# A change to a kernel

A Trainium2 kernel in raw Bass. Each change is traced through the code before it is run; then its result is given, and at the end why.

## The inputs

From the reference program:

~~~python
kernel_name = 'mk_adaln_d2_jaxref_r4_7f5164'
~~~

The reference program's inputs, by name, type and shape:

~~~text
L0_attn_x: float32 [8, 512, 256]
L0_attn_ln_g: float32 [256]
L0_attn_ln_b: float32 [256]
L0_attn_W_hidden: float32 [256, 1024]
L0_attn_b_hidden: float32 [1024]
L0_attn_W_qk: float32 [256, 512]
L0_attn_b_qk: float32 [512]
L0_attn_os_gamma: float32 [2, 512]
L0_attn_os_beta: float32 [2, 512]
L0_attn_W_out: float32 [512, 256]
L0_attn_b_out: float32 [256]
L0_ffn_router_w: float32 [8, 256]
L0_ffn_router_bias: float32 [8]
L0_ffn_sw1: float32 [256, 512]
L0_ffn_sw3: float32 [256, 512]
L0_ffn_sw2: float32 [512, 256]
L0_ffn_ew1: float32 [8, 256, 256]
L0_ffn_ew2: float32 [8, 256, 256]
L0_c: float32 [8, 256]
L0_wmod: float32 [256, 1536]
L1_attn_W_in: float32 [256, 1024]
L1_attn_conv_w: float32 [4, 1, 512]
L1_attn_conv_b: float32 [512]
L1_attn_W_x: float32 [512, 96]
L1_attn_W_dt: float32 [64, 512]
L1_attn_b_dt: float32 [512]
L1_attn_A_log: float32 [512, 16]
L1_attn_D: float32 [512]
L1_attn_W_out: float32 [512, 256]
L1_ffn_w1_w: float32 [1024, 256]
L1_ffn_w1_s: float32 [1024]
L1_ffn_w2_w: float32 [1024, 256]
L1_ffn_w2_s: float32 [1024]
L1_ffn_h1_w: float32 [1024, 1024]
L1_ffn_h1_s: float32 [1024]
L1_ffn_h2_w: float32 [1024, 1024]
L1_ffn_h2_s: float32 [1024]
L1_ffn_w3_w: float32 [256, 1024]
L1_ffn_w3_s: float32 [256]
L1_c: float32 [8, 256]
L1_wmod: float32 [256, 1536]
~~~

## The kernel

This version passes the check below. Parts that the changes do not touch are left out, as marked.

~~~python
from contextlib import ExitStack
import concourse.bass as bass
from concourse import mybir
F32 = mybir.dt.float32
U32 = mybir.dt.uint32
ALU = mybir.AluOpType
ACT = mybir.ActivationFunctionType
AX = mybir.AxisListType
P = 128
class Signal:
    def __init__(self, sem, per_batch):
        self.sem, self.per = sem, per_batch
    def at(self, b, k):
        return self.sem, b * self.per + k
    def all(self, b):
        return self.sem, (b + 1) * self.per
# ... lines 17 to 19 left out
    def sem(self, use):
        return self.sems[use % len(self.sems)]
    def all(self, use):
        return self.sem(use), (use // len(self.sems) + 1) * self.per
# ... lines 24 to 37 left out
def adaln_kernel(nc, ins, out, counts):
    pe, act, dve, pool, sp = nc.tensor, nc.scalar, nc.vector, nc.gpsimd, nc.sync
    B, S, D = ins["L0_attn_x"].shape
    TT, KD = S // P, D // P
# ... lines 42 to 44 left out
    E, _, HR = ins["L0_ffn_ew1"].shape
    KR = HR // P
    INTER = ins["L1_attn_W_in"].shape[1] // 2
    KI = INTER // P
    NST = ins["L1_attn_A_log"].shape[1]
    DTR = ins["L1_attn_W_dt"].shape[0]
    KC = ins["L1_attn_conv_w"].shape[1]
    PAD = KC - 1
    DH = ins["w1_T"].shape[1]
# ... lines 54 to 60 stand in the diff
    SA, CA, GA, SB_, CB, GB = range(NMOD)
    def scratch(name, shape):
# ... lines 63 to 68 stand in the diff
        return weights.rearrange("(k p) n -> p k n", p=P)
    def over_partitions(vector):
        return vector.partition_broadcast(P)
    x_in_v, x_mid_v, out_v = map(token_tiles, (ins["L0_attn_x"], x_mid, out))
    with ExitStack() as top:
        def signal(name, per_batch=1):
            return Signal(top.enter_context(nc.semaphore(name)), per_batch)
        def buffer_signal(name, buffers, per_use=16):
            return BufferSignal([top.enter_context(nc.semaphore(f"{name}{i}")) for i in range(buffers)], per_use)
        def sb_in(stack):
            return lambda name, shape, dt=F32: stack.enter_context(nc.sbuf_tensor(name, shape, dt))
        keep = sb_in(top)
        banks = [top.enter_context(nc.psum_tensor(f"bank{i}", [P, 512], F32)) for i in range(8)]
        ident = keep("ident", [P, P])
        minus_half = keep("minus_half", [P, TT])
        mod_T = keep("mod_T", [P, 2, B, NMOD * KD])
        w_in = keep("w_in", [P, KD, 2 * INTER])
        w_x = keep("w_x", [P, KI, NBC])
        w_dt = keep("w_dt", [DTR, INTER])
        w_out = keep("w_out", [P, KI, D])
        conv_w = keep("conv_w", [P, KC, KI])
        conv_b = keep("conv_b", [P, KI])
# ... lines 91 to 97 stand in the diff
            def __init__(self, name, sb):
                self.stat6 = sb(f"{name}_stat6", [P, TT, 6])
# ... lines 100 to 130 stand in the diff
            return i
        def products(out_, lhs, rhs, nk):
            for k in range(nk):
                i = pe.matmul(out_, lhs(k), rhs(k), start=(k == 0), stop=(k == nk - 1))
            return i
        def token_products(bank, n, lhs, rhs, nk):
            for j in range(2):
                t = 2 * n + j
                i = products(bank[:, j * D:(j + 1) * D], lambda k: lhs(k)[:, t * P:(t + 1) * P], rhs, nk)
            return i
        def pair_of(tile, n):
            return tile[:, 2 * n:2 * n + 2, :]
        def bank_pair(bank):
            return bank[:, :].rearrange("p (t d) -> p t d", t=2)
        def mod_col(layer, b, which, k):
            j = which * KD + k
            return mod_T[:, layer, b, j:j + 1]
        consts_made = signal("consts_made")
# ... lines 149 to 152 left out
        mod_stored = signal("mod_stored", 32)
        qk_weights_in, hid_weights_in = signal("qk_weights_in"), signal("hid_weights_in")
# ... lines 155 to 161 stand in the diff
            w_qk = sb("w_qk", [P, KD, HID])
            w_hid = sb("w_hid", [P, KD, 2 * HID])
# ... lines 164 to 167 left out
            w_up = sb("w_up", [P, E, KD, HR])
# ... lines 169 to 176 left out
            iota_e = sb("iota_e", [P, E])
            xA = [sb(f"xA{i}", [P, TT, D]) for i in range(3)]
            rowsA = [sb(f"rowsA{i}", [P, 4, D]) for i in range(3)]
            norm1, norm2, norm3 = Norm("norm1", sb), Norm("norm2", sb), Norm("norm3", sb)
# ... lines 181 to 250 left out
            def att_emptied(b, n):
                before, m = att_order[att_place[b, n] - 4]
                return ATT[m][0].at(before, ATT[m][1])
            def ffn_emptied(b, n):
                before, m = ffn_order[ffn_place[b, n] - 4]
# ... lines 256 to 259 left out
            def setup_sync():
# ... lines 261 to 286 left out
                sp.dma_start(a_neg[:, :, :], ins["L1_attn_A_log"].rearrange("(k p) n -> p k n", p=P)).then_inc(a_log_in.sem, 16)
                sp.dma_start(w_in[:, :, :], k_tiles(ins["L1_attn_W_in"])).then_inc(ssm_weights_in.sem, 16)
                sp.dma_start(w_x[:, :, :], k_tiles(ins["L1_attn_W_x"])).then_inc(ssm_weights_in.sem, 16)
                sp.dma_start(w_dt[:, :], ins["L1_attn_W_dt"]).then_inc(ssm_weights_in.sem, 16)
                sp.dma_start(w_out[:, :, :], k_tiles(ins["L1_attn_W_out"])).then_inc(ssm_weights_in.sem, 16)
                sp.dma_start(conv_w[:, :, :], ins["L1_attn_conv_w"]).then_inc(ssm_weights_in.sem, 16)
                sp.dma_start(conv_b[:, :], ins["L1_attn_conv_b"]).then_inc(ssm_weights_in.sem, 16)
                sp.dma_start(b_dt[:, :], ins["L1_attn_b_dt"]).then_inc(ssm_weights_in.sem, 16)
                sp.dma_start(d_skip[:, :], ins["L1_attn_D"]).then_inc(ssm_weights_in.sem, 16)
                for j, name in enumerate(("w1_s", "w2_s", "h1_s", "h2_s")):
                    sp.dma_start(sc_in[:, j, :], ins[f"L1_ffn_{name}"]).then_inc(mlp_scales_in.sem, 16)
                sp.dma_start(s3_row[:, :], over_partitions(ins["L1_ffn_w3_s"])).then_inc(mlp_scales_in.sem, 16)
            MOD_STEPS = 4 + 2 * 6
            def setup_pool():
                pool.memset(ident[:, :], 0.0).then_inc(consts_made.sem, 1)
                pool.wait_ge(consts_made.sem, 1)
                pool.affine_select(out=ident[:, :], in_=ident[:, :], compare_op=ALU.not_equal, fill=1.0, base=0,
# ... lines 304 to 313 stand in the diff
            def setup_tensor():
                pe.wait_ge(consts_made.sem, 2)
                pe.wait_ge(*c_act_made.all(0))
                for l in range(2):
                    for k in range(KD):
                        o = (l * KD + k) * B
                        i = pe.transpose(banks[0][:, o:o + B], c_act[:, l, k * P:(k + 1) * P], ident[0:B, 0:B])
                i.then_inc(cT_turned.sem, 1)
                pe.wait_ge(*cT_made.all(0))
                for l in range(2):
                    pe.wait_ge(*wmod_in[l].all(0))
                    for c in range(3):
                        bank = banks[1 + 3 * l + c]
# ... lines 327 to 329 left out
                for l in range(2):
                    bank = banks[6 + l]
# ... lines 332 to 334 left out
            def setup_vector():
# ... lines 336 to 348 left out
                for which in (GA, GB):
# ... lines 350 to 359 left out
                    dve.tensor_tensor(r, sgn[:, :, :], mag[:, :, :], ALU.mult).then_inc(mod_step.sem, 1)
                    done += 6
                for l in range(2):
                    dve.wait_ge(modT_turned.sem, l + 1)
                    dve.tensor_copy(mod_T[:, l, :, :].rearrange("p b j -> p j b"),
                                    banks[6 + l][:, 0:NMOD * KD * B].rearrange("p (j b) -> p j b", b=B)).then_inc(modT_made.sem, 1)
            def decay_rates_scalar():
                act.wait_ge(a_log_in.sem, 16)
                act.activation(a_neg[:, :, :], a_neg[:, :, :], ACT.Exp).then_inc(a_exped.sem, 1)
# ... lines 369 to 374 stand in the diff
                yield x1_at(b) - 60
                if b >= 3:
# ... lines 377 to 381 left out
                sp.dma_start(rowsA[b % 3][:, 0:3, :], mod_rows[0, b, 0:3].partition_broadcast(P)).then_inc(rowsA_in.sem(b), 16)
                sp.dma_start(rowsA[b % 3][:, 3:4, :], mod_rows[0, b, GB:GB + 1].partition_broadcast(P)).then_inc(rowsA_in.sem(b), 16)
            def att_vector(b):
# ... lines 385 to 387 left out
                norm_stats(norm1, b, x)
                yield x1 - 20
                if b:
# ... lines 391 to 397 stand in the diff
                dve.tensor_tensor(h_tok[:, :, :], xhatA[:, :, :], row_of(b, CA).broadcast_to([P, TT, D]), ALU.mult
                                  ).then_inc(h_step.sem, 1)
                yield x1 - 16
                dve.wait_ge(*h_step.at(b, 1))
                dve.tensor_tensor(h_tok[:, :, :], h_tok[:, :, :], row_of(b, SA).broadcast_to([P, TT, D]), ALU.add
# ... lines 403 to 422 left out
                for d in range(KH):
                    bank = att_bank(b, 14 + d)
# ... lines 425 to 439 left out
                for n in range(2):
                    bank = att_bank(b, 18 + n)
                    hp, xp = pair_of(h_tok, n), pair_of(x, n)
# ... lines 443 to 445 left out
                    dve.tensor_tensor(hp, hp, bank_pair(bank), ALU.add).then_inc(wo_added.sem, 1)
                    dve.wait_ge(*wo_added.at(b, n + 1))
                    dve.tensor_tensor(hp, hp, row_of(b, GA).broadcast_to([P, 2, D]), ALU.mult).then_inc(wo_gated.sem, 1)
                    dve.wait_ge(*wo_gated.at(b, n + 1))
                    dve.tensor_tensor(xp, xp, hp, ALU.add).then_inc(x1_made.sem, 1)
            def att_pool(b):
                x1 = x1_at(b)
                yield x1 - 23
                norm_rstd(norm1, b)
# ... lines 455 to 461 stand in the diff
                                   ).then_inc(hb_made.sem, 1)
                for t in range(TT):
# ... lines 464 to 467 left out
                    pool.tensor_tensor(k_tok[:, t, :], k_tok[:, t, :], os_rows[:, 1, 0, :], ALU.mult).then_inc(k_scaled.sem, 1)
# ... lines 469 to 472 left out
            def att_scalar(b):
                x1 = x1_at(b)
                for k in range(KD):
                    bank = att_bank(b, k)
# ... lines 477 to 486 left out
                for j in range(2 * KH):
                    d, half = divmod(j, 2)
                    bank = att_bank(b, 6 + j)
# ... lines 490 to 497 left out
                for d in range(KH):
                    bank = att_bank(b, 14 + d)
                    yield x1 + 16.5 + 1.8 * d
                    act.wait_ge(*sim_neg.at(b, d + 1))
                    act.activation(bank[:, :], bank[:, :], ACT.Exp, bias=smax[:, d:d + 1], scale=1.0 / S,
                                   accum_out=esum[:, d:d + 1]).then_inc(sim_exp.sem, 1)
            def att_tensor(b):
                x1 = x1_at(b)
                def tile(n):
                    if att_place[b, n] >= 4:
# ... lines 508 to 514 stand in the diff
                pe.wait_ge(*nT_made.all(b))
                if b == 0:
                    pe.wait_ge(qk_weights_in.sem, 6 * 16)
                for t in range(TT):
                    yield x1 + 2 + t
                    products(tile(2 + t)[:, :], lambda k: nT[:, k, t * P:(t + 1) * P], lambda k: w_qk[:, k, :], KD
# ... lines 521 to 523 left out
                for j in range(2 * KH):
                    d, half = divmod(j, 2)
# ... lines 526 to 550 left out
            def ffn_vector(b):
# ... lines 552 to 604 left out
                for m in range(KS):
                    bank = ffn_bank(b, 4 + 2 * m)
# ... lines 607 to 612 left out
                for e in range(E):
                    for n in range(2):
                        bank = ffn_bank(b, down_tile[e] + n)
# ... lines 616 to 632 left out
            def ffn_scalar(b):
                x1 = x1_at(b)
                for k in range(KD):
                    bank = ffn_bank(b, k)
# ... lines 637 to 640 left out
                    act.activation(fT[b % 2][:, k, :], bank[:, :], ACT.Identity, bias=mod_col(0, b, SB_, k),
                                   scale=mod_col(0, b, CB, k)).then_inc(fT_made.sem, 1)
                bank = ffn_bank(b, 2)
# ... lines 644 to 647 left out
                for m in range(KS):
                    bank = ffn_bank(b, 3 + 2 * m)
# ... lines 650 to 656 left out
                for n in range(2):
                    bank = ffn_bank(b, 11 + n)
# ... lines 659 to 663 left out
                for e in range(E):
                    for m in range(KR):
                        bank = ffn_bank(b, up_tile[e] + m)
# ... lines 667 to 672 left out
                        act.activation(e_act[:, e % 2, m, :], bank[:, :], ACT.Gelu).then_inc(up_act.sem, 1)
            def ffn_tensor(b):
                x1 = x1_at(b)
                f = fT[b % 2]
                def tile(n):
                    if ffn_place[b, n] >= 4:
                        pe.wait_ge(*ffn_emptied(b, n))
                    return ffn_bank(b, n)
# ... lines 681 to 687 stand in the diff
                pe.wait_ge(*fT_made.all(b))
                if b == 0:
                    pe.wait_ge(shared_weights_in.sem, 5 * 16)
                bank = tile(2)
                for t in range(TT):
                    i = products(bank[:, t * E:(t + 1) * E], lambda k: f[:, k, t * P:(t + 1) * P], lambda k: w_router[:, k, :], KD)
# ... lines 694 to 735 left out
            sp.wait_ge(ssm_weights_in.sem, 8 * 16)
            sp.wait_ge(mlp_scales_in.sem, 5 * 16)
            nc.all_engine_barrier()
        with ExitStack() as stack:
            sb = sb_in(stack)
            normB, normM = Norm("normB", sb), Norm("normM", sb)
# ... lines 742 to 753 stand in the diff
            gate = sb("gate", [P, KI, S])
            dt = sb("dt", [P, KI, S])
            tokB = dt[:, 0:2, :].rearrange("p a (t d) -> p (a t) d", d=D)
# ... lines 757 to 763 stand in the diff
            h_w = sb("h_w", [P, HW, KF, P])
            xM = [sb(f"xM{i}", [P, TT, D]) for i in range(2)]
            gbM = [sb(f"gbM{i}", [P, D]) for i in range(2)]
            f0, f1 = sb("f0", [P, KF, S]), sb("f1", [P, KF, S])
            xhatM = f1[:, 0:2, :].rearrange("p a (t d) -> p (a t) d", d=D)
            hTM = f1[:, 2:4, :]
            silu_w = sb("silu_w", [P, 2, S])
            tokM = sb("tokM", [P, 2, D])
            xB_in, gaB_in = buffer_signal("xB_in", 2), buffer_signal("gaB_in", 2)
            pad_made = signal("pad_made")
            b_turned, hT_made = signal("b_turned", KD), signal("hT_made", KD)
            raw_done, raw_made = signal("raw_done", KI), signal("raw_made", KI)
            tap_made, h_made = signal("tap_made", KI * KC), signal("h_made", KI)
            gate_done, gate_made = signal("gate_done", KI), signal("gate_made", KI)
# ... lines 778 to 788 stand in the diff
            up1_done, up2_done, silu_made, up_made = (signal(n, KF) for n in ("up1_done", "up2_done", "silu_made", "up_made"))
            h_done, h_act = signal("h_done", 2 * KF), signal("h_act", 2 * KF)
            last_done, last_scaled, out_made = signal("last_done", 2), signal("last_scaled", 2), signal("out_made", 2)
# ... lines 792 to 824 stand in the diff
                if b:
                    pool.wait_ge(*summed.all(b - 1))
                    pool.nop(nofuse=True)
# ... lines 828 to 854 stand in the diff
                dve.wait_ge(*xB_in.all(b))
                norm_stats(normB, b, x)
                yield at0 + 5
                if b:
                    dve.wait_ge(*summed.all(b - 1))
                norm_apply(normB, b, x, xhatB)
                for c in range(KI):
                    o = cv[:, c % 2, :]
                    yield at0 + 15 + 3 * c
                    dve.wait_ge(*raw_made.at(b, c + 1))
# ... lines 865 to 871 left out
                    for tap in range(1, KC):
                        dve.wait_ge(*tap_made.at(b, c * KC + tap))
                        dve.scalar_tensor_tensor(out=o, in0=raw[:, c, tap:tap + S], scalar=conv_w[:, tap, c:c + 1], in1=o,
                                                 op0=ALU.mult, op1=ALU.add).then_inc(tap_made.sem, 1)
                for n in range(KI // 2):
                    pair = slice(2 * n, 2 * n + 2)
                    yield at0 + 40 + 4 * n
                    dve.wait_ge(*sp_ln.at(b, n + 1))
                    dve.wait_ge(*relu_made.at(b, 2 * n + 2))
                    dve.tensor_tensor(dt[:, pair, :], sp_t[:, :, 0, :], sp_t[:, :, 1, :], ALU.add).then_inc(dt_made.sem, 1)
# ... lines 882 to 925 stand in the diff
                        dve.wait_ge(*out_stored.all(b - 2))
                    dve.tensor_tensor(pair_of(xM[b % 2], n), tp, xp_, ALU.add).then_inc(xM_made.sem, 1)
            def ssm_scalar(b):
                at0 = T_B * b
# ... lines 930 to 947 stand in the diff
                    if b and c == 0:
                        act.wait_ge(*so_done.all(b - 1))
                    act.activation(hcv[:, c, :], cv[:, c % 2, :], ACT.Silu, bias=conv_b[:, c:c + 1]).then_inc(h_made.sem, 1)
# ... lines 951 to 963 stand in the diff
                        act.activation(sp_t[:, j, 0, :], bank[:, :], ACT.Abs, bias=b_dt[:, c:c + 1]).then_inc(abs_made.sem, 1)
                        act.activation(sp_t[:, j, 1, :], bank[:, :], ACT.Relu, bias=b_dt[:, c:c + 1]).then_inc(relu_made.sem, 1)
                    act.wait_ge(*abs_made.at(b, 2 * n + 2))
# ... lines 967 to 1008 stand in the diff
                    yield at0 + 12 + c
                    pe.wait_ge(*hT_made.all(b))
                    products(tile(KD + c)[:, :], lambda k: w_in[:, k, c * P:(c + 1) * P], lambda k: hT[:, k, :], KD
                             ).then_inc(raw_done.sem, 1)
                for c in range(KI):
                    yield at0 + 16 + c
                    products(tile(KD + KI + c)[:, :], lambda k: w_in[:, k, INTER + c * P:INTER + (c + 1) * P],
                             lambda k: hT[:, k, :], KD).then_inc(gate_done.sem, 1)
                yield at0 + 31
                pe.wait_ge(*h_made.all(b))
                products(tile(KD + 2 * KI)[0:NBC, :], lambda k: w_x[:, k, :], lambda k: hcv[:, k, :], KI).then_inc(xp_done.sem, 1)
                for c in range(KI):
                    yield at0 + 35 + c
# ... lines 1022 to 1039 stand in the diff
                yield T_B * b + 20
                if b == 0:
# ... lines 1042 to 1044 left out
                yield T_B * (b + 1) + 1
                if b >= 2:
                    sp.wait_ge(*g3_made.all(b - 2))
                sp.dma_start(gbM[b % 2][:, :], mod_rows[1, b, GB].partition_broadcast(P)).then_inc(gbM_in.sem(b), 16)
# ... lines 1049 to 1060 left out
            def mlp_vector(b):
                at0, x = T_B * (b + 1), xM[b % 2]
# ... lines 1063 to 1092 left out
            def mlp_scalar(b):
                at0 = T_B * (b + 1)
                for k in range(KD):
                    yield at0 + 11 + k
                    act.wait_ge(*m_turned.at(b, k + 1))
                    act.activation(hTM[:, k, :], mlp_bank(b, k)[:, :], ACT.Identity, bias=mod_col(1, b, SB_, k),
                                   scale=mod_col(1, b, CB, k)).then_inc(mT_made.sem, 1)
                for m in range(KF):
# ... lines 1101 to 1106 left out
                    if b == 0 and m == 0:
                        act.wait_ge(mlp_scales_in.sem, 5 * 16)
                    act.activation(silu_w[:, m % 2, :], mlp_bank(b, KD + 2 * m)[:, :], ACT.Silu, scale=sc_in[:, 0, m:m + 1]
                                   ).then_inc(silu_made.sem, 1)
                for i in range(2 * KF):
                    layer, m = divmod(i, KF)
                    yield pair_at(b, i // 2) + 7 + i % 2
                    act.wait_ge(*h_done.at(b, i + 1))
                    act.activation((f1, f0)[layer][:, m, :], mlp_bank(b, HID_TILE + i)[:, :], ACT.Gelu,
                                   scale=sc_in[:, 2 + layer, m:m + 1]).then_inc(h_act.sem, 1)
# ... lines 1117 to 1127 stand in the diff
                    yield at0 + 13 + 4.3 * m
                    if m == 0:
# ... lines 1130 to 1132 left out
                    products(tile(KD + 2 * m)[:, :], lambda k: w1[:, k, m * P:(m + 1) * P], lambda k: hTM[:, k, :], KD
# ... lines 1134 to 1192 left out
~~~

## The check

Each version is built for the chip and then run in the instruction-level simulator with its race detector on. The run must end, and the outputs must be finite and agree with the reference within bounds. A version can fail by a data race, a semaphore race, a deadlock, NaN or inf, wrong values, a read of memory that it has not written, or a refusal by the build. The simulator fills memory that was never written with NaN and refuses most reads of bytes that still belong to an earlier tile. The race detector takes semaphore waits and drains, with what follows from them, as order. Queue order serves between TensorE's matmuls and transposes, except in the row-tile case below; on another engine it does not order a compute instruction's write after an earlier compute instruction's read, whatever the distance. It also counts as data races, when nothing orders them, two engines on one PSUM bank and 32-partition quadrant, reads included; two matmuls from different row tiles of one tiling mode into one bank and quadrant; and two Pool instructions in which different Q7 cores both read or both write the same 16 partitions, the cores being counted from each operand's start partition. A wait on an engine's compute instruction covers its earlier compute instructions. Most reads of SBUF or PSUM bytes last written under another tensor's name are refused, padding included.

## Change 1, to the kernel above

~~~diff
--- before.py
+++ after.py
@@ -54,7 +54,7 @@
     KF = DH // P
     HC = KI // 2
     HALVES = KI // HC
-    STEPS = NST * HALVES
+    STEPS = NST * KI
     NBC = DTR + 2 * NST
     EPS = 1e-5
     NMOD = 6
@@ -63,6 +63,7 @@
         return nc.dram_tensor(name, shape, F32, kind="Internal").ap()
     mod_rows = scratch("mod_rows", (2, B, NMOD, D))
     x_mid = scratch("x_mid", (B, S, D))
+    bc_rows = scratch("bc_rows", (2, 2, NST, S))
     def token_tiles(dram):
         return dram.rearrange("b (t p) d -> b p t d", p=P)
     def k_tiles(weights):
@@ -91,7 +92,7 @@
         b_dt = keep("b_dt", [P, KI])
         d_skip = keep("d_skip", [P, KI])
         a_neg = keep("a_neg", [P, KI, NST])
-        pick = keep("pick", [NBC, 2 * NST])
+        skip_diag = keep("skip_diag", [P, KI, P])
         s3_row = keep("s3_row", [P, D])
         sc_in = keep("sc_in", [P, 4, KF])
         class Norm:
@@ -100,31 +101,28 @@
                 self.stat = sb(f"{name}_stat", [P, TT, 2])
                 self.veps = sb(f"{name}_veps", [P, TT])
                 self.rstd = sb(f"{name}_rstd", [P, TT])
-                self.halves_made = signal(f"{name}_halves_made")
-                self.stat_made = signal(f"{name}_stat_made")
-                self.veps_made = signal(f"{name}_veps_made")
+                self.step = signal(f"{name}_step", 4)
                 self.rstd_made = signal(f"{name}_rstd_made")
-                self.xhat_made = signal(f"{name}_xhat_made")
         def norm_stats(norm, b, x):
             for t in range(TT):
                 i = dve.bn_stats(norm.stat6[:, t, :], x[:, t, :])
-            i.then_inc(norm.halves_made.sem, 1)
-            dve.wait_ge(*norm.halves_made.all(b))
+            i.then_inc(norm.step.sem, 1)
+            dve.wait_ge(*norm.step.at(b, 1))
             dve.nop(nofuse=True)
             for t in range(TT):
                 i = dve.bn_aggr(norm.stat[:, t, :], norm.stat6[:, t, :])
-            i.then_inc(norm.stat_made.sem, 1)
-            dve.wait_ge(*norm.stat_made.all(b))
-            dve.tensor_scalar(norm.veps[:, :], norm.stat[:, :, 1], EPS, None, ALU.add).then_inc(norm.veps_made.sem, 1)
+            i.then_inc(norm.step.sem, 1)
+            dve.wait_ge(*norm.step.at(b, 2))
+            dve.tensor_scalar(norm.veps[:, :], norm.stat[:, :, 1], EPS, None, ALU.add).then_inc(norm.step.sem, 1)
         def norm_rstd(norm, b):
-            pool.wait_ge(*norm.veps_made.all(b))
+            pool.wait_ge(*norm.step.at(b, 3))
             pool.tensor_tensor(norm.rstd[:, :], norm.veps[:, :], minus_half[:, :], ALU.pow).then_inc(norm.rstd_made.sem, 1)
         def norm_apply(norm, b, x, xhat):
             dve.wait_ge(*norm.rstd_made.all(b))
             for t in range(TT):
                 i = dve.tensor_scalar(xhat[:, t, :], x[:, t, :], norm.stat[:, t, 0:1], norm.rstd[:, t:t + 1],
                                       ALU.subtract, ALU.mult)
-            i.then_inc(norm.xhat_made.sem, 1)
+            i.then_inc(norm.step.sem, 1)
         def turn_tokens(bank, src, k):
             for t in range(TT):
                 i = pe.transpose(bank[:, t * P:(t + 1) * P], src[:, t, k * P:(k + 1) * P], ident[:, :])
@@ -155,7 +153,7 @@
         wo_weights_in, shared_weights_in = signal("wo_weights_in"), signal("shared_weights_in")
         expert_weights_in, ssm_weights_in = signal("expert_weights_in"), signal("ssm_weights_in")
         a_log_in, a_exped, a_made = signal("a_log_in"), signal("a_exped"), signal("a_made")
-        mlp_scales_in = signal("mlp_scales_in")
+        diag_made, mlp_scales_in = signal("diag_made"), signal("mlp_scales_in")
         joined = signal("joined")
         with ExitStack() as stack:
             sb = sb_in(stack)
@@ -304,10 +302,6 @@
                                    pattern=[[-1, P]], channel_multiplier=1).then_inc(consts_made.sem, 1)
                 pool.memset(minus_half[:, :], -0.5)
                 pool.iota(iota_e[:, :], pattern=[[1, E]], base=0, channel_multiplier=0, allow_small_or_imprecise_dtypes=True)
-                pool.memset(pick[:, :], 0.0).then_inc(consts_made.sem, 1)
-                pool.wait_ge(consts_made.sem, 3)
-                pool.affine_select(out=pick[:, :], in_=pick[:, :], compare_op=ALU.not_equal, fill=1.0, base=-DTR,
-                                   pattern=[[-1, 2 * NST]], channel_multiplier=1).then_inc(consts_made.sem, 1)
             def setup_scalar():
                 act.wait_ge(*c_in.all(0))
                 act.activation(c_act[:, :, :], c_tok[:, :, :], ACT.Silu).then_inc(c_act_made.sem, 1)
@@ -369,6 +363,10 @@
             def decay_rates_vector():
                 dve.wait_ge(*a_exped.all(0))
                 dve.tensor_scalar(a_neg[:, :, :], a_neg[:, :, :], -1.0, None, ALU.mult).then_inc(a_made.sem, 1)
+                dve.wait_ge(ssm_weights_in.sem, 8 * 16)
+                for c in range(KI):
+                    i = dve.tensor_scalar(skip_diag[:, c, :], ident[:, :], d_skip[:, c:c + 1], None, ALU.mult)
+                i.then_inc(diag_made.sem, 1)
             def row_of(b, which):
                 return rowsA[b % 3][:, which:which + 1, :]
             def att_sync(b):
@@ -391,7 +389,7 @@
                     dve.wait_ge(*n_turned.all(b - 1))
                 norm_apply(norm1, b, x, xhatA)
                 yield x1 - 18
-                dve.wait_ge(*norm1.xhat_made.all(b))
+                dve.wait_ge(*norm1.step.all(b))
                 dve.wait_ge(*rowsA_in.all(b))
                 if b:
                     dve.wait_ge(*hb_made.all(b - 1))
@@ -455,7 +453,7 @@
                 yield x1 - 11
                 norm_rstd(norm2, b)
                 yield x1 - 4
-                pool.wait_ge(*norm2.xhat_made.all(b))
+                pool.wait_ge(*norm2.step.all(b))
                 if b == 0:
                     pool.wait_ge(wo_weights_in.sem, 2 * 16)
                 pool.tensor_tensor(h_tok[:, :, :], h_tok[:, :, :], bout_row[:, None, :].broadcast_to([P, TT, D]), ALU.add
@@ -508,7 +506,7 @@
                         pe.wait_ge(*att_emptied(b, n))
                     return att_bank(b, n)
                 yield x1
-                pe.wait_ge(*norm2.xhat_made.all(b))
+                pe.wait_ge(*norm2.step.all(b))
                 for k in range(KD):
                     turn_tokens(tile(k), xhatA, k).then_inc(n_turned.sem, 1)
                 yield x1 + 2
@@ -681,7 +679,7 @@
                 yield x1 + 44
                 if b == 0:
                     pe.wait_ge(modT_made.sem, 2)
-                pe.wait_ge(*norm3.xhat_made.all(b))
+                pe.wait_ge(*norm3.step.all(b))
                 for k in range(KD):
                     turn_tokens(tile(k), xhatF, k).then_inc(f_turned.sem, 1)
                 yield x1 + 46
@@ -742,12 +740,14 @@
             xB = [sb(f"xB{i}", [P, TT, D]) for i in range(2)]
             gaB = [sb(f"gaB{i}", [P, D]) for i in range(2)]
             RAW = KI * (PAD + S)
-            work = sb("work", [P, max(RAW + 6 * S, 5 * HC * S)])
+            BC, IN, WG = 4, 3, 3
+            work = sb("work", [P, max(RAW + 6 * S, (2 * BC + IN + WG) * S)])
             raw = work[:, 0:RAW].rearrange("p (c s) -> p c s", c=KI)
             cv = work[:, RAW:RAW + 2 * S].rearrange("p (c s) -> p c s", c=2)
             sp_t = work[:, RAW + 2 * S:RAW + 6 * S].rearrange("p (a b s) -> p a b s", a=2, b=2)
-            dA = work[:, 0:2 * HC * S].rearrange("p (a j s) -> p a j s", a=2, j=HC)
-            st = work[:, 2 * HC * S:5 * HC * S].rearrange("p (a j s) -> p a j s", a=3, j=HC)
+            bc = work[:, 0:2 * BC * S].rearrange("p (i w s) -> p i w s", i=BC, w=2)
+            d_in = work[:, 2 * BC * S:(2 * BC + IN) * S].rearrange("p (i s) -> p i s", i=IN)
+            w_st = work[:, (2 * BC + IN) * S:(2 * BC + IN + WG) * S].rearrange("p (i s) -> p i s", i=WG)
             xp = sb("xp", [NBC, S])
             hcv = sb("hcv", [P, KI, S])
             y = hcv
@@ -757,7 +757,6 @@
             u = sb("u", [P, KI, S])
             xhatB = u[:, 0:2, :].rearrange("p a (t d) -> p (a t) d", d=D)
             hT = u[:, 2:4, :]
-            bcb = sb("bcb", [P, 2, 2, S])
             w1, w2 = sb("w1", [P, KD, DH]), sb("w2", [P, KD, DH])
             w3 = sb("w3", [P, KF, D])
             HW = 4
@@ -778,11 +777,12 @@
             xp_done, xp_made = signal("xp_done"), signal("xp_made")
             dt_done, abs_made, relu_made = signal("dt_done", KI), signal("abs_made", KI), signal("relu_made", KI)
             sp_exp, sp_ln, dt_made, u_made = (signal(n, KI // 2) for n in ("sp_exp", "sp_ln", "dt_made", "u_made"))
-            edge_made, skip_made = signal("edge_made"), signal("skip_made", KI)
-            spread_done, spread_made = signal("spread_done", 2 * NST), signal("spread_made", 2 * NST)
-            dA_made, scanned, weighed, summed = (signal(n, STEPS) for n in ("dA_made", "scanned", "weighed", "summed"))
-            in_pool, in_dve = signal("in_pool", STEPS // 2), signal("in_dve", STEPS // 2)
-            y_gated, so_done, so_gated, xM_made = (signal(n, 2) for n in ("y_gated", "so_done", "so_gated", "xM_made"))
+            bc_stored, bc_in = buffer_signal("bc_stored", 2), buffer_signal("bc_in", BC)
+            y_begun = signal("y_begun", KI)
+            dA_made, in_made, scanned, weighed, summed = (signal(n, STEPS) for n in
+                                                          ("dA_made", "in_made", "scanned", "weighed", "summed"))
+            y_gated = signal("y_gated", KI)
+            so_done, so_gated, xM_made = (signal(n, 2) for n in ("so_done", "so_gated", "xM_made"))
             mlp_weights_in, gbM_in, g3_made = signal("mlp_weights_in"), buffer_signal("gbM_in", 2), signal("g3_made")
             h_in = buffer_signal("h_in", HW)
             m_turned, mT_made = signal("m_turned", KD), signal("mT_made", KD)
@@ -792,33 +792,55 @@
             out_stored = buffer_signal("out_stored", 2)
             SSM = [(hT_made, k + 1) for k in range(KD)] + [(raw_made, c + 1) for c in range(KI)]
             SSM += [(gate_made, c + 1) for c in range(KI)] + [(xp_made, 1)] + [(relu_made, c + 1) for c in range(KI)]
-            SPREAD = len(SSM)
-            SSM += [(spread_made, r + 1) for r in range(2 * NST)] + [(so_gated, n + 1) for n in range(2)]
+            SSM_RING = (5, 6, 7, 3, 4)
+            def ssm_bank(n):
+                return banks[SSM_RING[n % 5]]
+            def out_bank(n):
+                return banks[5 + n]
+            def y_bank(c):
+                return banks[3 + c % HC]
+            def state_bank(s):
+                return banks[5 + s % 3]
+            def step(s):
+                half, rest = divmod(s, NST * HC)
+                n, j = divmod(rest, HC)
+                return n, half * HC + j, half * NST + n
+            def step_of(use, j):
+                return use * HC + j
             MLP = [(mT_made, k + 1) for k in range(KD)]
             for m in range(KF):
                 MLP += [(silu_made, m + 1), (up_made, m + 1)]
             HID_TILE = len(MLP)
             MLP += [(h_act, i + 1) for i in range(2 * KF)] + [(last_scaled, n + 1) for n in range(2)]
-            def ssm_bank(b, n):
-                return banks[4 + (b * len(SSM) + n) % 4]
             def mlp_bank(b, n):
-                return banks[(b * len(MLP) + n) % 4]
-            def ssm_emptied(b, n):
-                before, m = divmod(b * len(SSM) + n - 4, len(SSM))
-                return SSM[m][0].at(before, SSM[m][1])
+                return banks[(b * len(MLP) + n) % 3]
             def mlp_emptied(b, n):
-                before, m = divmod(b * len(MLP) + n - 4, len(MLP))
+                before, m = divmod(b * len(MLP) + n - 3, len(MLP))
                 return MLP[m][0].at(before, MLP[m][1])
-            T_B = 275
+            T_B = 240
             FRONT = 50
+            STEP = 2.8
             def step_at(b, s):
-                return T_B * b + FRONT + 6.5 * s
+                return T_B * b + FRONT + STEP * s
             def ssm_sync(b):
                 yield T_B * b - 60
                 if b >= 2:
                     sp.wait_ge(*xM_made.all(b - 2))
                 sp.dma_start(xB[b % 2][:, :, :], x_mid_v[b]).then_inc(xB_in.sem(b), 16)
                 sp.dma_start(gaB[b % 2][:, :], mod_rows[1, b, GA].partition_broadcast(P)).then_inc(gaB_in.sem(b), 16)
+                yield T_B * b + 34
+                sp.wait_ge(*xp_made.all(b))
+                sp.dma_start(bc_rows[b % 2].rearrange("w n s -> (w n) s"), xp[DTR:NBC, :]).then_inc(bc_stored.sem(b), 16)
+                yield T_B * b + 37
+                sp.wait_ge(*bc_stored.all(b))
+                sp.wait_ge(*u_made.all(b))
+                for use in range(HALVES * NST):
+                    yield step_at(b, step_of(use - BC, HC) + 1)
+                    if use >= BC:
+                        sp.wait_ge(*weighed.at(b, step_of(use - BC, HC)))
+                    i = HALVES * NST * b + use
+                    sp.dma_start(bc[:, i % BC, :, :], bc_rows[b % 2, :, use % NST, :].partition_broadcast(P)
+                                 ).then_inc(bc_in.sem(i), 16)
             def ssm_pool(b):
                 at0 = T_B * b
                 yield at0
@@ -828,27 +850,16 @@
                 pool.memset(raw[:, :, 0:PAD], 0.0).then_inc(pad_made.sem, 1)
                 yield at0 + 3
                 norm_rstd(normB, b)
-                yield at0 + FRONT - 3
-                pool.wait_ge(*u_made.all(b))
-                pool.nop(nofuse=True)
-                pool.memset(dA[:, :, :, 0:1], 0.0).then_inc(edge_made.sem, 1)
                 for s in range(STEPS):
-                    n, half = divmod(s, HALVES)
-                    if s % 2 == 0:
-                        yield step_at(b, s) - 3.5
-                        pool.wait_ge(*spread_made.at(b, 2 * n + 1))
-                        if s >= 3:
-                            pool.wait_ge(*summed.at(b, s - 2))
-                        pool.tensor_tensor(st[:, s % 3, :, :], u[:, half * HC:(half + 1) * HC, :],
-                                           bcb[:, n % 2, 0:1, :].broadcast_to([P, HC, S]), ALU.mult).then_inc(in_pool.sem, 1)
-                    yv = y[:, half * HC:(half + 1) * HC, :]
-                    yield step_at(b, s) + 5
+                    n, c, use = step(s)
+                    i = HALVES * NST * b + use
+                    yield step_at(b, s) - 3
                     if s == 0:
-                        pool.wait_ge(*skip_made.all(b))
-                    if s >= HALVES:
-                        pool.wait_ge(*summed.at(b, s - HALVES + 1))
-                    pool.wait_ge(*weighed.at(b, s + 1))
-                    pool.tensor_tensor(yv, yv, st[:, s % 3, :, :], ALU.add).then_inc(summed.sem, 1)
+                        pool.wait_ge(*u_made.all(b))
+                    pool.wait_ge(*bc_in.all(i))
+                    if s >= IN:
+                        pool.wait_ge(*scanned.at(b, s - IN + 1))
+                    pool.tensor_tensor(d_in[:, s % IN, :], u[:, c, :], bc[:, i % BC, 0, :], ALU.mult).then_inc(in_made.sem, 1)
             def ssm_vector(b):
                 at0, x = T_B * b, xB[b % 2]
                 yield at0
@@ -882,44 +893,43 @@
                     dve.wait_ge(*dt_made.at(b, n + 1))
                     dve.wait_ge(*h_made.all(b))
                     dve.tensor_tensor(u[:, pair, :], dt[:, pair, :], hcv[:, pair, :], ALU.mult).then_inc(u_made.sem, 1)
+                def scan(s):
+                    bank = state_bank(s)
+                    dve.wait_ge(*in_made.at(b, s + 1))
+                    dve.wait_ge(*dA_made.at(b, s + 1))
+                    dve.tensor_tensor_scan(bank[:, :], bank[:, :], d_in[:, s % IN, :], 0.0, ALU.mult, ALU.add
+                                           ).then_inc(scanned.sem, 1)
+                def weigh(s):
+                    i = HALVES * NST * b + step(s)[2]
+                    dve.wait_ge(*scanned.at(b, s + 1))
+                    if s >= WG:
+                        dve.wait_ge(*summed.at(b, s - WG + 1))
+                    dve.tensor_tensor(w_st[:, s % WG, :], state_bank(s)[:, :], bc[:, i % BC, 1, :], ALU.mult
+                                      ).then_inc(weighed.sem, 1)
+                def gate_output(c):
+                    dve.wait_ge(*summed.at(b, (c // HC + 1) * HC * NST))
+                    dve.tensor_tensor(y[:, c, :], y_bank(c)[:, :], gate[:, c, :], ALU.mult).then_inc(y_gated.sem, 1)
                 for s in range(STEPS):
-                    n, half = divmod(s, HALVES)
-                    sv = st[:, s % 3, :, :]
-                    if s % 2:
-                        yield step_at(b, s) - 1
-                        if s == 1:
-                            dve.wait_ge(*u_made.all(b))
-                        dve.wait_ge(*spread_made.at(b, 2 * n + 1))
-                        if s >= 3:
-                            dve.wait_ge(*summed.at(b, s - 2))
-                        dve.tensor_tensor(sv, u[:, half * HC:(half + 1) * HC, :],
-                                          bcb[:, n % 2, 0:1, :].broadcast_to([P, HC, S]), ALU.mult).then_inc(in_dve.sem, 1)
                     yield step_at(b, s)
-                    if s == 0:
-                        dve.wait_ge(*edge_made.all(b))
-                    if s % 2:
-                        dve.wait_ge(*in_dve.at(b, s // 2 + 1))
-                    else:
-                        dve.wait_ge(*in_pool.at(b, s // 2 + 1))
-                    dve.wait_ge(*dA_made.at(b, s + 1))
-                    flat = sv.rearrange("p j s -> p (j s)")
-                    dve.tensor_tensor_scan(flat, dA[:, s % 2, :, :].rearrange("p j s -> p (j s)"), flat, 0.0, ALU.mult, ALU.add
-                                           ).then_inc(scanned.sem, 1)
-                    yield step_at(b, s) + 3
-                    dve.wait_ge(*scanned.at(b, s + 1))
-                    dve.wait_ge(*spread_made.at(b, 2 * n + 2))
-                    dve.tensor_tensor(sv, sv, bcb[:, n % 2, 1:2, :].broadcast_to([P, HC, S]), ALU.mult).then_inc(weighed.sem, 1)
-                yield step_at(b, STEPS) + 2
-                dve.wait_ge(*summed.all(b))
-                for n in range(2):
-                    pair = slice(2 * n, 2 * n + 2)
-                    dve.tensor_tensor(y[:, pair, :], y[:, pair, :], gate[:, pair, :], ALU.mult).then_inc(y_gated.sem, 1)
+                    scan(s)
+                    if s:
+                        yield step_at(b, s) + 0.6 * STEP
+                        weigh(s - 1)
+                    if s == HC * NST + 2:
+                        yield step_at(b, s) + 0.9 * STEP
+                        gate_output(0)
+                        gate_output(1)
+                yield step_at(b, STEPS)
+                weigh(STEPS - 1)
+                yield step_at(b, STEPS) + 1
+                gate_output(2)
+                gate_output(3)
                 for n in range(2):
                     tp, xp_ = pair_of(tokB, n), pair_of(x, n)
                     yield step_at(b, STEPS) + 9 + 4 * n
                     dve.wait_ge(*so_done.at(b, n + 1))
                     dve.wait_ge(*gaB_in.all(b))
-                    dve.tensor_tensor(tp, bank_pair(ssm_bank(b, len(SSM) - 2 + n)),
+                    dve.tensor_tensor(tp, bank_pair(out_bank(n)),
                                       gaB[b % 2][:, None, :].broadcast_to([P, 2, D]), ALU.mult).then_inc(so_gated.sem, 1)
                     dve.wait_ge(*so_gated.at(b, n + 1))
                     if b >= 2 and n == 0:
@@ -930,18 +940,18 @@
                 for k in range(KD):
                     yield at0 + 9 + k
                     act.wait_ge(*b_turned.at(b, k + 1))
-                    act.activation(hT[:, k, :], ssm_bank(b, k)[:, :], ACT.Identity, bias=mod_col(1, b, SA, k),
+                    act.activation(hT[:, k, :], ssm_bank(k)[:, :], ACT.Identity, bias=mod_col(1, b, SA, k),
                                    scale=mod_col(1, b, CA, k)).then_inc(hT_made.sem, 1)
                 for c in range(KI):
                     yield at0 + 13 + c
                     act.wait_ge(*raw_done.at(b, c + 1))
-                    act.activation(raw[:, c, PAD:], ssm_bank(b, KD + c)[:, :], ACT.Copy).then_inc(raw_made.sem, 1)
+                    act.activation(raw[:, c, PAD:], ssm_bank(KD + c)[:, :], ACT.Copy).then_inc(raw_made.sem, 1)
                 for c in range(KI):
                     yield at0 + 17 + c
                     act.wait_ge(*gate_done.at(b, c + 1))
                     if b and c == 0:
                         act.wait_ge(*y_gated.all(b - 1))
-                    act.activation(gate[:, c, :], ssm_bank(b, KD + KI + c)[:, :], ACT.Silu).then_inc(gate_made.sem, 1)
+                    act.activation(gate[:, c, :], ssm_bank(KD + KI + c)[:, :], ACT.Silu).then_inc(gate_made.sem, 1)
                 for c in range(KI):
                     yield at0 + 21 + 3 * c
                     act.wait_ge(*tap_made.at(b, (c + 1) * KC))
@@ -951,13 +961,13 @@
                 yield at0 + 33
                 act.wait_ge(*xp_done.all(b))
                 if b:
-                    act.wait_ge(*spread_done.all(b - 1))
-                act.activation(xp[:, :], ssm_bank(b, KD + 2 * KI)[0:NBC, :], ACT.Copy).then_inc(xp_made.sem, 1)
+                    act.wait_ge(*bc_stored.all(b - 1))
+                act.activation(xp[:, :], ssm_bank(KD + 2 * KI)[0:NBC, :], ACT.Copy).then_inc(xp_made.sem, 1)
                 for n in range(KI // 2):
                     yield at0 + 36 + 4 * n
                     for j in range(2):
                         c = 2 * n + j
-                        bank = ssm_bank(b, KD + 2 * KI + 1 + c)
+                        bank = ssm_bank(KD + 2 * KI + 1 + c)
                         act.wait_ge(*dt_done.at(b, c + 1))
                         if n and j == 0:
                             act.wait_ge(*dt_made.at(b, n))
@@ -967,42 +977,27 @@
                     act.activation(sp_t[:, :, 0, :], sp_t[:, :, 0, :], ACT.Exp, scale=-1.0).then_inc(sp_exp.sem, 1)
                     act.wait_ge(*sp_exp.at(b, n + 1))
                     act.activation(sp_t[:, :, 0, :], sp_t[:, :, 0, :], ACT.Ln, bias=1.0).then_inc(sp_ln.sem, 1)
-                yield at0 + FRONT - 3
-                act.wait_ge(*u_made.all(b))
-                for c in range(KI):
-                    act.activation(y[:, c, :], hcv[:, c, :], ACT.Copy, scale=d_skip[:, c:c + 1]).then_inc(skip_made.sem, 1)
-                def spread(n, which, freed):
-                    act.wait_ge(*spread_done.at(b, 2 * n + which + 1))
-                    if n >= 2:
-                        act.wait_ge(*freed.at(b, (n - 1) * HALVES))
-                    act.activation(bcb[:, n % 2, which, :], ssm_bank(b, SPREAD + 2 * n + which)[:, :], ACT.Copy
-                                   ).then_inc(spread_made.sem, 1)
                 for s in range(STEPS):
-                    n, half = divmod(s, HALVES)
-                    if half == 0:
-                        yield step_at(b, s) - 6
-                        spread(n, 0, scanned)
-                        yield step_at(b, s) - 5
-                        spread(n, 1, weighed)
-                    yield step_at(b, s) - 4
+                    n, c, use = step(s)
+                    yield step_at(b, s) - 1.5
                     if s == 0:
-                        act.wait_ge(*edge_made.all(b))
+                        act.wait_ge(*u_made.all(b))
                         if b == 0:
                             act.wait_ge(*a_made.all(0))
-                    if s >= 2:
-                        act.wait_ge(*scanned.at(b, s - 1))
-                    for j in range(HC):
-                        c = half * HC + j
-                        i = act.activation(dA[:, s % 2, j, 1:], dt[:, c, 1:], ACT.Exp, scale=a_neg[:, c, n:n + 1])
-                    i.then_inc(dA_made.sem, 1)
+                    if s >= 3:
+                        act.wait_ge(*weighed.at(b, s - 2))
+                    act.activation(state_bank(s)[:, :], dt[:, c, :], ACT.Exp, scale=a_neg[:, c, n:n + 1]).then_inc(dA_made.sem, 1)
             def ssm_tensor(b):
                 at0 = T_B * b
                 def tile(n):
-                    if b or n >= 4:
-                        pe.wait_ge(*ssm_emptied(b, n))
-                    return ssm_bank(b, n)
+                    if n >= 5:
+                        signal_, m = SSM[n - 5]
+                        pe.wait_ge(*signal_.at(b, m))
+                    elif b and n == 0:
+                        pe.wait_ge(*so_gated.all(b - 1))
+                    return ssm_bank(n)
                 yield at0 + 8
-                pe.wait_ge(*normB.xhat_made.all(b))
+                pe.wait_ge(*normB.step.all(b))
                 for k in range(KD):
                     turn_tokens(tile(k), xhatB, k).then_inc(b_turned.sem, 1)
                 for c in range(KI):
@@ -1022,18 +1017,26 @@
                     pe.wait_ge(*xp_made.all(b))
                     products(tile(KD + 2 * KI + 1 + c)[:, :], lambda k: w_dt[:, c * P:(c + 1) * P], lambda k: xp[0:DTR, :], 1
                              ).then_inc(dt_done.sem, 1)
-                for n in range(NST):
-                    for which in range(2):
-                        r = which * NST + n
-                        yield step_at(b, n * HALVES) - 7 + which
-                        products(tile(SPREAD + 2 * n + which)[:, :],
-                                 lambda k: pick[DTR:NBC, r:r + 1].broadcast_to([2 * NST, P]),
-                                 lambda k: xp[DTR:NBC, :], 1).then_inc(spread_done.sem, 1)
+                def begin_output(c):
+                    bank = y_bank(c)
+                    if c < HC:
+                        pe.wait_ge(*u_made.all(b))
+                    else:
+                        pe.wait_ge(*y_gated.at(b, c - HC + 1))
+                    pe.matmul(bank[:, :], skip_diag[:, c, :], hcv[:, c, :], start=True, stop=False).then_inc(y_begun.sem, 1)
+                for s in range(STEPS):
+                    n, c, use = step(s)
+                    if n == 0:
+                        yield step_at(b, s) + STEP - 1
+                        begin_output(c)
+                    yield step_at(b, s) + 2 * STEP
+                    pe.wait_ge(*weighed.at(b, s + 1))
+                    pe.matmul(y_bank(c)[:, :], ident[:, :], w_st[:, s % WG, :], start=False, stop=(n == NST - 1)
+                              ).then_inc(summed.sem, 1)
                 for n in range(2):
                     yield step_at(b, STEPS) + 5 + n
                     pe.wait_ge(*y_gated.all(b))
-                    token_products(tile(len(SSM) - 2 + n), n, lambda k: y[:, k, :], lambda k: w_out[:, k, :], KI
-                                   ).then_inc(so_done.sem, 1)
+                    token_products(out_bank(n), n, lambda k: y[:, k, :], lambda k: w_out[:, k, :], KI).then_inc(so_done.sem, 1)
             def pair_at(b, p):
                 return T_B * (b + 1) + 55 + 24 * p
             def mlp_sync(b):
@@ -1117,11 +1120,11 @@
             def mlp_tensor(b):
                 at0 = T_B * (b + 1)
                 def tile(n):
-                    if b or n >= 4:
+                    if b or n >= 3:
                         pe.wait_ge(*mlp_emptied(b, n))
                     return mlp_bank(b, n)
                 yield at0 + 10
-                pe.wait_ge(*normM.xhat_made.all(b))
+                pe.wait_ge(*normM.step.all(b))
                 for k in range(KD):
                     turn_tokens(tile(k), xhatM, k).then_inc(m_turned.sem, 1)
                 for m in range(KF):
~~~

### Trace

1. The hunks in order.
- STEPS becomes NST*KI. DRAM `bc_rows` and SBUF `skip_diag` are new; `pick` and its two Pool instructions go.
- Norm's four DVE semaphores merge into `step` (4 per batch), and readers of `xhat_made` move to `step.all`.
- `decay_rates_vector` builds `skip_diag`.
- `work` is carved into `bc` (4 slots), `d_in` (3) and `w_st` (3); `bcb` goes.
- Banks: SSM front ring 5,6,7,3,4; y 3,4; states 5,6,7; output 5,6; MLP 0..2. T_B is 240, STEP 2.8.
- SP stores xp rows and broadcasts them back. Pool makes `d_in`, ACT puts exp in PSUM, DVE scans and weighs, and PE sums.

2. Sizes. `xhatB = u[:, 0:2, :]` and `bank_pair` give S=512, D=256, TT=4, KD=2; `hT = u[:, 2:4, :]` goes with KI=4, HC=2. With KC=4, RAW=2060, so `work` was max(5132, 5120)=5132 floats and is now max(5132, 14*512)=7168: +8144 B. `skip_diag` adds 2048 B and `bcb` removes 8192 B. Net growth is under 2 KiB; the total cannot be formed. Fifteen norm semaphores go, so their number falls.

3. Does merging the norm semaphores let a wait pass early? For b=1 the values are 5 (bn_stats), 6 (bn_aggr), 7 (veps), 8 (xhat), all increments from DVE in one order. Pool waits for 7; `norm_apply` waits for `rstd_made`, so 8 follows Pool's read. The next `norm_stats` stands after the apply in the printed norm1 and normB. Each value has one meaning.

4. Are constants still covered? PE still waits for `consts_made` 2, reached by ident's affine_select. DVE reads `ident` for `skip_diag`; if after setup_vector, its wait on `modT_turned` follows PE's wait on 2. The call order is left out. `d_skip` is covered by `ssm_weights_in` 128. Nothing printed waits on `diag_made`, but PE first reads `skip_diag` after `u_made.all(b)`, a later DVE instruction, which covers it.

5. Front ring, tiles 0..14. Tile 5 (bank 5) waits `hT_made` 1; tile 10 (bank 5) waits SSM[5], `raw_made` 4; tile 14 (bank 4) waits SSM[9], `gate_made` 4. Each wait names the emptier of the same bank. For b=1, tile 0 waits `so_gated.all(0)`, after every weigh and y gate of batch 0. Every bank is free.

6. Overlay of `work`. SP's first `bc` load waits `u_made.all(b)`. DVE's u products wait `dt_made` (its reads of sp_t) and `h_made.all` (ACT's reads of cv); the taps precede them. Pool's `d_in` has the same wait. `w_st` begins at float 5632, above 5132. In the next batch Pool's pad memset and DVE's norm apply wait `summed.all(b-1)`, and ACT's raw write follows through hT. `summed` follows `weighed`, which follows `scanned` and `in_made`, and these follow `bc_in`. All views carry one tensor name.

7. DRAM trip. xp[DTR:NBC] has 2*NST rows, matching "(w n) s"; w=0 is the former which=0. The load waits `bc_stored.all(b)`, full multiples of 16 on the semaphore of b%2. As the Trainium skill's DMA page says, only the full count means the data landed, and here each in-flight slot has its own semaphore. ACT rewrites xp after `bc_stored.all(b-1)`. Row set b%2 was last read in b-2, long waited for by Pool.

8. `bc` slots. Use 4 goes to slot 0 after `weighed` count (4-4)*2+2=2, steps 0 and 1, both steps of use 0. Their weighs follow the scans, which follow Pool's reads. Use 0 of the next batch has `u_made.all`, after `summed.all` of the last. Each slot is read out before reload.

9. Steps. s=0: ACT writes bank 5 after `u_made.all`, which follows its own relu reads; Pool waits `bc_in`; DVE scans bank 5 in place with `d_in` slot 0. s=3: Pool waits scanned 1, ACT waits weighed 1, weigh(3) waits summed 1: slot 0 or bank 5 free in each case. s=63, if NST is 16: scanned 61, weighed 61, summed 61, bank 5. ACT writes bank s%3 while DVE is on the other two, so no bank is shared. Scan and weigh each take one PSUM tensor input and write fp32; initial 0.0 replaces the zeroed edge column.

10. Accumulation. c=0 starts bank 3 with skip_diag × hcv, c=1 starts bank 4, then identity matmuls add with start=False. The PSUM page says start clears only that bank's bits, and no other group stands open in 3 or 4. Diagonal times hcv gives D*h per partition, equal to the removed ACT copy.

11. Does the half switch deadlock? With NST=16, PE at s=32 waits y_gated 1, which DVE issues after scan(34) and weigh(33). Scan(34) needs weighed 32 and scanned 32 through ACT and Pool, both reachable. Weigh(33) needs summed 31, and gate_output(0) needs summed 32; PE's matmul 31 stands before begin_output(2) in the generator. So y_gated comes. begin_output(3) waits y_gated 2, so bank 4 is not written under its read. Gate 0 overwrites hcv[:,0], whereas begin_output(2) reads hcv[:,2]. In the interval, near 142 to 148 in schedule units, printed MLP work on ACT stands at 55+24p+7, at 134 and 158, so it does not interpose a cycle.

12. Output. PE waits `y_gated.all`, 4, after summed 64 and all weighs, then writes banks 5 and 6. DVE reads them after so_done. tokB overwrites dt after every exp read.

13. MLP with three banks: up2 of m waits silu of m-1, and up1 of m waits up of m-2; both precede in data order. The residue of batch and tile is kept in `mlp_emptied`. Could T_B=240 put batch b+1's start before batch b's end on PE? `pair_at(b, p)` ends at 127 for KF=4 and 223 for KF=8, against 250 for the next first tile. The closing yields are left out; nothing printed makes a cycle.

14. SP's wait for u_made at +37 holds later loads until about +48. PE's need before that is front work with no new SP load, and the hidden pairs start at +55. No printed cycle.

15. Forecast: no certain fault is found. The riskiest new access is ACT's exp into a state bank that DVE scans and weighs; `act.wait_ge(*weighed.at(b, s - 2))` closes it. Remaining risk lies in the left-out MLP schedule under the shorter T_B, and in space.

Verdict before the run: it passes the check (chance of passing: 80 in 100).

### Result

The version failed with a data race.

~~~text
RaceCondition: Single-core race (core 0)
READ(minus_half) without proper synchronization with prior op WRITE(minus_half) which is Pool instruction #8, but this READ is only synchronized with Pool instructions through #7.
Prior Instruction I-152 :  PL Memset out=[dt.float32@minus_half_set:[[4, 128], [1, 4]]] mode=Const constant=3204448256 
Current Instruction I-155 :  PL TensorTensor wait:S[norm1_step]>=3 out=[dt.float32@norm1_rstd_set:[[4, 128], [1, 4]]] in=[dt.float32@norm1_veps_set:[[4, 128], [1, 4]], dt.float32@minus_half_set:[[4, 128], [1, 4]]] op=AluOpType.pow  update:S[norm1_rstd_made]++1
~~~

## Trying a fix

The message names I-152, Pool instruction #8, the memset that writes `minus_half`, and I-155, the `pow` of `norm_rstd` for norm1 on the same engine. I-155 waits for `norm1_step` 3, a DVE count, and is synchronized with Pool only through #7. In `setup_pool` the memset of `minus_half` carries no increment. The version before had `pick`'s memset raise `consts_made` to 3, and `pool.wait_ge(consts_made.sem, 3)` behind it covered the memset and `iota_e`. The change removed both lines with `pick`; step 4 checked only `ident` and `d_skip`. The repair must give Pool a completion wait or an explicit drain that covers the memset before its first `pow`. The increment goes on the iota, the later write, so one wait covers both constants for every norm. PE's wait for 2 keeps its meaning.

~~~diff
--- before.py
+++ after.py
@@ -302,5 +302,7 @@
                                    pattern=[[-1, P]], channel_multiplier=1).then_inc(consts_made.sem, 1)
                 pool.memset(minus_half[:, :], -0.5)
-                pool.iota(iota_e[:, :], pattern=[[1, E]], base=0, channel_multiplier=0, allow_small_or_imprecise_dtypes=True)
+                pool.iota(iota_e[:, :], pattern=[[1, E]], base=0, channel_multiplier=0, allow_small_or_imprecise_dtypes=True
+                          ).then_inc(consts_made.sem, 1)
+                pool.wait_ge(consts_made.sem, 3)
             def setup_scalar():
                 act.wait_ge(*c_in.all(0))
~~~

The counts are 1 for ident's memset, 2 for its affine_select and 3 for the iota, so the wait is satisfiable and every later `pow` follows the `minus_half` write. The third increment follows the two that PE's wait counts, as `pick`'s did. No memory or semaphore is added. The remaining risk is a fault that this early race hid, in the left-out MLP schedule or the new scan pipeline; the printed waits there hold up on a recount. Chance of passing: 80 in 100.

The patched version deadlocked.

~~~text
DeadlockException: Deadlock detected!
simulate(): machine quiescent with 16 timeline(s) still parked — deadlock:
  Core 0: DVE waits for an instruction of its own.
  Core 0: DVE is stuck at I-14131 (BNStats, kernel.py:10
~~~

### A second try, on top of the first

The race of the first try is gone; it had hidden a deadlock. The message is cut, but says that DVE is stuck at a BNStats waiting for an instruction of its own. Of the printed signals, `xM_made` fits: `mlp_vector(b)` takes `x` from `xM[b % 2]`, with `at0` at `T_B * (b + 1)`, and likely waits `xM_made.all(b)` before its stats. If NST is 16 and KI is 4, `step_at(b, STEPS)` is `T_B * b` + 50 + 2.8 * 64 = 229.2, and the second output pair is yielded at 229.2 + 13 = 242.2. With `T_B = 240` the MLP's stats come before it in DVE's queue. Formerly the end was 50 + 6.5 * 32 + 13 = 271, below 275. A repair can put the period past the tail. Restoring 275 also restores the batch crossing of the left-out MLP schedule.

~~~diff
--- before.py
+++ after.py
@@ -820,5 +820,5 @@
                 before, m = divmod(b * len(MLP) + n - 3, len(MLP))
                 return MLP[m][0].at(before, MLP[m][1])
-            T_B = 240
+            T_B = 275
             FRONT = 50
             STEP = 2.8
~~~

The last `xM_made` is issued at 242.2 and the MLP of that batch begins near 275, so DVE issues the producer before the wait. Outside SP's queue, offsets between `ssm_*(b + 1)` and `mlp_*(b)` do not depend on `T_B`; the crossing between MLP batches returns to the order that passed. No space or count changes. What remains is a cycle between the new scan steps and left-out MLP lines near the half switch, or a race behind the deadlock. Chance of passing: 82 in 100.

The patched version passed the check.

The run confirms both patches together for the check; the patched version was not run on a chip. The race and the deadlock are cured, at the cost of the shorter period. `T_B = 275` exceeds the 242.2 asked for; a smaller value above it, or an earlier tail in `ssm_vector`, is another place. The MLP's wait and first yield were guessed, NST=16 and KI=4 were assumed, and the lines that order each queue by the yields are left out; so the cause of the deadlock is inferred from the cut message and from the pass. The first try said that step 4 checked only `ident` and `d_skip`; it also checked `skip_diag`.

## Why change 1 failed

By the check's stated rule, a wait on an engine's compute instruction covers its earlier compute instructions. The wait that went with `pick` protected both constants that way; queue order on Pool gives no such cover.

On the chip the reported pair probably does no harm. Both operands are 128 partitions by 4 columns, so each Q7 core reads what it wrote, and the Trainium skill's GPSIMD page reports stale reads where a different core wrote. The read also comes after a DVE chain.

The second rule: an engine waits in the order in which its instructions were issued, so a producer on the same engine must be issued before its wait. The yields set that order, and a batch's tail must therefore come before the next stage that consumes it.

On a chip. Only the checker objects to the reported pair; by the code and the pages no harm to the result on a chip follows from it (not run).

The trace in hindsight. Step 4 asked "Are constants still covered?" and tested `ident`, `d_skip` and the new `skip_diag`. Step 1 had recorded that `pick` "and its two Pool instructions go", but not the wait between them.

The printed lines showed the race: the deleted wait for 3 was the only printed later Pool wait on a Pool increment in setup. Step 3 followed the wait of `norm_rstd` for `veps` and never asked about the other operand.

Step 13 tested the shorter `T_B` for PE and the MLP's pairs, not for DVE, although the tail's yields in `ssm_vector` are printed. Step 15 did leave risk in the MLP schedule under that period, but ranked the exp into a state bank as riskiest.

Step 2 also overstates its derivation: the `xhatB` view and `bank_pair` fit any S that is a multiple of 256, once D=256. The message's 4 columns for `minus_half` confirm TT=4, hence S=512.

To carry over. When a change deletes a wait on an engine's completion, list every earlier read and write of that engine that the wait also covered, with or without an increment of its own, and find for each later access that conflicts with it, the engine's own included, the order that now covers it. When it shortens a schedule's period, recompute on each engine where a batch's last yield falls against the first consumer of the next stage.
